# A change to a kernel

A Trainium2 kernel in raw Bass. Each change is traced through the code before it is run; then its result is given, and at the end why.

## The inputs

From the reference program:

~~~python
kernel_name = 'mk_metaformer_d1_conv_nchw1024_d4a4d3'
~~~

The reference program's inputs, by name, type and shape:

~~~text
x: float32 [1, 1024, 64, 64]
L0_conv_log_A: float32 [64]
L0_conv_dt_w: float32 [1, 64]
L0_conv_dt_b: float32 [1]
L0_conv_ln_w: float32 [64, 64]
L0_conv_ln_b: float32 [64, 64]
L0_ffn_in_proj_w: float32 [4096, 1024]
L0_ffn_conv1d_w: float32 [2048, 1, 4]
L0_ffn_conv1d_bias: float32 [2048]
L0_ffn_x_proj_w: float32 [96, 2048]
L0_ffn_dt_proj_w: float32 [2048, 64]
L0_ffn_dt_proj_bias: float32 [2048]
L0_ffn_A_log: float32 [2048, 16]
L0_ffn_D: float32 [2048]
L0_ffn_conv1d_b_w: float32 [2048, 1, 4]
L0_ffn_conv1d_b_bias: float32 [2048]
L0_ffn_x_proj_b_w: float32 [96, 2048]
L0_ffn_dt_proj_b_w: float32 [2048, 64]
L0_ffn_dt_proj_b_bias: float32 [2048]
L0_ffn_A_b_log: float32 [2048, 16]
L0_ffn_D_b: float32 [2048]
L0_ffn_out_proj_w: float32 [1024, 2048]
~~~

## The kernel

This version passes the check below. Parts that the changes do not touch are left out, as marked.

~~~python
from contextlib import ExitStack
import concourse.bass as bass
from concourse import mybir
F32 = mybir.dt.float32
ALU = mybir.AluOpType
ACT = mybir.ActivationFunctionType
P = 128
C = 1024
HW = 4096
ROW = 64
NT = HW // P
KT = C // P
DI = 2048
DB = DI // P
NS = 16
R = 64
XO = R + 2 * NS
T = 512
NCH = HW // T
TB = T // P
TAPS = 4
HALO = TAPS - 1
G = 4
NG = NS // G
NOUT = 6
PN = [0, 3, 6, 9]
VN = [n for n in range(NS) if n not in PN]
NV, NP = len(VN), len(PN)
NW = 4
EPS_C, EPS_HW, EPS_T = 1e-6, 1e-5, 1e-5
FMAX = 3.4028234663852886e38
LOAD = 16
def ds(start, n):
    return bass.ds(start, n)
def hold(eng, sem, value, passed):
    eng.wait_ge(sem, value)
    eng.sem_inc(passed, 1)
class Scope:
    def __init__(self, nc, stage):
        self.nc, self.stage, self.stack, self.sems = nc, stage, ExitStack(), []
    def __enter__(self):
        self.stack.__enter__()
        return self
    def __exit__(self, *a):
        self.stack.__exit__(*a)
        if self.sems:
            self.nc.clear_and_free_semaphores(self.sems)
            self.nc.all_engine_barrier()
    def sb(self, name, shape):
        return self.stack.enter_context(self.nc.sbuf_tensor(f"{self.stage}_{name}", shape, F32))
    def ps(self, name, shape):
        return self.stack.enter_context(self.nc.psum_tensor(f"{self.stage}_{name}", shape, F32))
    def sem(self, name):
        self.sems.append(self.nc.alloc_semaphore(f"{self.stage}_{name}"))
        return self.sems[-1]
    def block(self):
        return self.stack.enter_context(self.nc.Block())
def stage_channel_norm(nc, passed, xn, ident, mean_w, mean_ps, x_d):
    NX = 3
    FULL, LEFT = NT // NX, NT % NX
    with Scope(nc, "n1") as sc:
# ... lines 62 to 74 left out
        @block.gpsimd
        def _(pool):
            nc.gpsimd.memset(ident[:], 0.0).then_inc(const_ready, 1)
            pool.wait_ge(const_ready, 1)
            nc.gpsimd.affine_select(out=ident[:], in_=ident[:], compare_op=ALU.not_equal, fill=1.0, base=0,
                                    pattern=[[-1, P]], channel_multiplier=1).then_inc(const_ready, 1)
            nc.gpsimd.memset(mean_w[:], 1.0 / HW).then_inc(const_ready, 1)
            nc.gpsimd.memset(zero[:], 0.0).then_inc(const_ready, 1)
        @block.sync
        def _(sp):
            for i in range(NX):
                sp.dma_start(xin[:, i], x_v[:, :, i * P:(i + 1) * P]).then_inc(x_loaded[i], LOAD)
            def reload(j, i):
                sp.wait_ge(transposed, j * NX + i + 1)
                sp.dma_start(xin[:, i], x_v[:, :, ds(j * (NX * P) + (NX + i) * P, P)]).then_inc(x_loaded[i], LOAD)
            with sp.Fori(0, FULL - 1) as j:
                for i in range(NX):
                    reload(j, i)
            for i in range(LEFT):
                reload(FULL - 1, i)
# ... lines 95 to 99 left out
            def transpose(j, i):
                pe.wait_ge(x_loaded[i], (j + 1) * LOAD)
                pe.wait_ge(normalised, j * NX + i + 1)
                for k in range(KT):
                    last = nc.tensor.matmul(xt[:, i, k * P:(k + 1) * P], xin[:, i, k], ident[:], is_transpose=True,
                                            start=(k % 4 == 0), stop=(k % 4 == 3))
                last.then_inc(transposed, 1)
            def add_to_mean(j, i):
                pe.wait_ge(normalised, j * NX + i + NX + 1)
                for h in range(2):
                    nc.tensor.matmul(mean_ps[:, h * 512:(h + 1) * 512], mean_w[:],
                                     xn[:, ds(j * (NX * C) + i * C + h * 512, 512)], start=False, stop=False)
# ... lines 112 to 122 left out
        def _(dve):
            def statistics(j, i):
                dve.wait_ge(transposed, j * NX + i + 1)
                for h in range(2):
                    last = nc.vector.bn_stats(stats[:, i, h], xt[:, i, h * 512:(h + 1) * 512])
                last.then_inc(chain, 1)
                hold(dve, chain, j * (2 * NX) + i * 2 + 1, passed)
                nc.vector.bn_aggr(mv[:, i], stats[:, i].rearrange("p a b -> p (a b)")).then_inc(chain, 1)
                dve.wait_ge(chain, j * (2 * NX) + i * 2 + 2)
                nc.vector.tensor_scalar(mv[:, i, 1:2], mv[:, i, 1:2], EPS_C, None, ALU.add).then_inc(var_ready, 1)
            def normalise(j, i):
                dve.wait_ge(std_ready, j * NX + i + 1)
                nc.vector.reciprocal(rstd[:, i:i + 1], std[:, i:i + 1]).then_inc(inverted, 1)
                dve.wait_ge(inverted, j * NX + i + 1)
                nc.vector.tensor_scalar(xn[:, ds(j * (NX * C) + i * C, C)], xt[:, i], mv[:, i, 0:1],
                                        rstd[:, i:i + 1], ALU.subtract, ALU.mult).then_inc(normalised, 1)
            dve.sem_inc(normalised, NX)
            statistics(0, 0)
# ... lines 141 to 149 left out
        def _(act):
            def root(j, i):
                act.wait_ge(var_ready, j * NX + i + 1)
                nc.scalar.activation(std[:, i:i + 1], mv[:, i, 1:2], ACT.Sqrt).then_inc(std_ready, 1)
            with act.Fori(0, FULL) as j:
                for i in range(NX):
                    root(j, i)
            for i in range(LEFT):
                root(FULL, i)
def stage_pixel_variance(nc, xn, mean_w, mean_ps, rstd2):
    with Scope(nc, "n2") as sc:
# ... lines 161 to 166 left out
        @block.gpsimd
        def _(pool):
            nc.gpsimd.memset(zero[:], 0.0).then_inc(zero_ready, 1)
        @block.vector
        def _(dve):
            with dve.Fori(0, NT) as t:
                nc.vector.tensor_tensor(xn[:, ds(t * C, C)], xn[:, ds(t * C, C)], mean_ps[:],
                                        ALU.subtract).then_inc(centred, 1)
            dve.wait_ge(var_done, 1)
            nc.vector.tensor_scalar(rstd2[:], var_ps[:], EPS_HW, None, ALU.add).then_inc(chain, 1)
            dve.wait_ge(chain, 2)
            nc.vector.reciprocal(rstd2[:], rstd2[:]).then_inc(chain, 1)
        @block.scalar
        def _(act):
            with act.Fori(0, NT // 2) as j:
                for s in range(2):
                    act.wait_ge(zero_ready, 1)
                    act.wait_ge(summed, j * 2 + s + 1)
                    act.wait_ge(centred, j * 2 + s + 1)
                    nc.scalar.activation(sq[:, s], xn[:, ds(j * (2 * C) + s * C, C)], ACT.Square).then_inc(squared, 1)
            act.wait_ge(chain, 1)
            nc.scalar.activation(rstd2[:], rstd2[:], ACT.Sqrt).then_inc(chain, 1)
        @block.tensor
        def _(pe):
# ... lines 191 to 203 left out
            last.then_inc(var_done, 1)
def stage_channel_scan(nc, passed, xn, ident, rstd2, mv, x_d, lnw_d, lnb_d, dtw_d, dtb_d, loga_d):
    with Scope(nc, "n3") as sc:
        lnw, lnb, aneg = sc.sb("lnw", [P, NT]), sc.sb("lnb", [P, NT]), sc.sb("aneg", [P, NT])
# ... lines 208 to 219 left out
        sp_done, decay_done, scan_done = sc.sem("sp_done"), sc.sem("decay_done"), sc.sem("scan_done")
# ... lines 221 to 225 left out
        def _(sp):
            for dst, src in ((lnw, lnw_d), (lnb, lnb_d), (aneg, loga_d), (dtw, dtw_d), (dtb, dtb_d)):
                sp.dma_start(dst[:], src).then_inc(par_loaded, LOAD)
            for s in range(2):
                sp.dma_start(xin[:, s], x_v[:, :, s * P:(s + 1) * P]).then_inc(x_loaded[s], LOAD)
            with sp.Fori(0, NT // 2 - 1) as j:
                for s in range(2):
                    sp.wait_ge(transposed, j * 2 + s + 1)
                    sp.dma_start(xin[:, s], x_v[:, :, ds(j * (2 * P) + (2 + s) * P, P)]).then_inc(x_loaded[s], LOAD)
        @block.gpsimd
        def _(pool):
            with pool.Fori(0, NT) as t:
                nc.gpsimd.tensor_tensor(xn[:, ds(t * C, C)], xn[:, ds(t * C, C)], rstd2[:],
                                        ALU.mult).then_inc(scaled, 1)
        @block.vector
        def _(dve):
# ... lines 242 to 246 left out
            dve.wait_ge(setup, 3)
            nc.vector.tensor_scalar(row_w[:], row_w[:], dtw[:], None, ALU.mult).then_inc(setup, 1)
            dve.sem_inc(added, 2)
            def affine(j):
                for s in range(2):
                    dve.wait_ge(scaled, j * 2 + s + 1)
                    nc.vector.tensor_scalar(xn[:, ds(j * (2 * C) + s * C, C)], xn[:, ds(j * (2 * C) + s * C, C)],
                                            lnw[:, ds(j * 2 + s, 1)], lnb[:, ds(j * 2 + s, 1)],
                                            ALU.mult, ALU.add).then_inc(normed, 1)
            def relu(j):
                for s in range(2):
                    dve.wait_ge(dt_done, j * 2 + s + 1)
                    dve.wait_ge(decay_done, j * 2 + s + 1)
                    nc.vector.tensor_scalar(sp_[:, s], dt_ps[:, s], dtb[:], 0.0, ALU.add,
                                            ALU.max).then_inc(relu_done, 1)
            def add_log(j):
                for s in range(2):
                    dve.wait_ge(log_done, j * 2 + s + 1)
                    dve.wait_ge(relu_done, j * 2 + s + 1)
                    nc.vector.tensor_tensor(sp_[:, s], sp_[:, s], mag[:, s], ALU.add).then_inc(sp_done, 1)
            def scan(j):
                for s in range(2):
                    dve.wait_ge(decay_done, j * 2 + s + 3)
                    dve.wait_ge(added, j * 2 + s + 1)
                    nc.vector.tensor_tensor_scan(scanned[:, s], decay[:, s], xn[:, ds(j * (2 * C) + s * C, C)], 0.0,
                                                 ALU.mult, ALU.add).then_inc(scan_done, 1)
                for s in range(2):
                    dve.wait_ge(scan_done, j * 2 + s + 3)
                    dve.wait_ge(transposed, j * 2 + s + 1)
                    nc.vector.tensor_tensor(xn[:, ds(j * (2 * C) + s * C, C)], scanned[:, s], xt[:, s],
# ... lines 277 to 288 left out
            def step(j, before=True, after=True):
                if after:
                    affine(j + 1)
                relu(j)
                if before:
                    scan(j - 1)
                add_log(j)
# ... lines 296 to 302 left out
        def _(act):
            act.wait_ge(par_loaded, 5 * LOAD)
            nc.scalar.activation(aneg[:], aneg[:], ACT.Exp).then_inc(achain, 1)
            act.wait_ge(achain, 1)
            nc.scalar.mul(aneg[:], aneg[:], -1.0).then_inc(achain, 1)
# ... lines 308 to 310 left out
            with act.Fori(0, NT // 2) as j:
# ... lines 312 to 314 left out
                for s in range(2):
                    act.wait_ge(ab_done, j * 4 + s + 1)
                    nc.scalar.activation(mag[:, s], mag[:, s], ACT.Exp, scale=-1.0).then_inc(ab_done, 1)
                for s in range(2):
                    act.wait_ge(ab_done, j * 4 + s + 3)
                    nc.scalar.activation(mag[:, s], mag[:, s], ACT.Ln, bias=1.0).then_inc(log_done, 1)
                for s in range(2):
                    act.wait_ge(par_loaded, 5 * LOAD)
                    act.wait_ge(sp_done, j * 2 + s + 1)
                    act.wait_ge(scan_done, j * 2 + s + 1)
                    nc.scalar.activation(decay[:, s], sp_[:, s], ACT.Exp,
                                         scale=aneg[:, ds(j * 2 + s, 1)]).then_inc(decay_done, 1)
        @block.tensor
        def _(pe):
            def dt_rows(j, ahead):
                for s in range(2):
                    pe.wait_ge(normed, j * 2 + s + 1)
                    if ahead:
                        pe.wait_ge(ab_done, j * 4 - 4 + s + 1)
                    for h in range(2):
                        last = nc.tensor.matmul(dt_ps[:, s, h * 512:(h + 1) * 512], row_w[:],
                                                xn[:, ds(j * (2 * C) + s * C + h * 512, 512)], start=True, stop=True)
                    last.then_inc(dt_done, 1)
            def transpose(j):
                for s in range(2):
                    pe.wait_ge(x_loaded[s], (j + 1) * LOAD)
                    pe.wait_ge(added, j * 2 + s + 1)
                    for k in range(KT):
                        last = nc.tensor.matmul(xt[:, s, k * P:(k + 1) * P], xin[:, s, k], ident[:], is_transpose=True,
                                                start=(k % 4 == 0), stop=(k % 4 == 3))
                    last.then_inc(transposed, 1)
# ... lines 346 to 350 left out
            transpose(NT // 2 - 1)
def stage_token_norm(nc, xn, ident, mv, hnT_d, x1T_d, x_pad_d):
    with Scope(nc, "n4") as sc:
        rstd, nmr = sc.sb("rstd", [P, NT]), sc.sb("nmr", [P, NT])
# ... lines 355 to 368 left out
        @block.gpsimd
        def _(pool):
            nc.gpsimd.memset(zero[:], 0.0).then_inc(zero_ready, 1)
            with pool.Fori(0, NT // 2) as j:
                for s in range(2):
                    pool.wait_ge(x_t, j * 2 + s + 1)
                    nc.gpsimd.tensor_copy(xs[:, s], xn[:, ds(j * (2 * C) + s * C, C)]).then_inc(x_moved, 1)
        @block.vector
        def _(dve):
# ... lines 378 to 382 left out
            nc.vector.scalar_tensor_tensor(nmr[:], mv3[:, :, 0], -1.0, rstd[:], ALU.mult,
                                           ALU.mult).then_inc(stats_ready, 1)
            with dve.Fori(0, NT // 2) as j:
                for s in range(2):
# ... lines 387 to 390 left out
        def _(act):
# ... lines 392 to 394 left out
            with act.Fori(0, NT // 2) as j:
                for s in range(2):
                    act.wait_ge(stats_ready, 1)
                    act.wait_ge(hn_t, j * 2 + s + 1)
                    nc.scalar.activation(hn[:, s], xn[:, ds(j * (2 * C) + s * C, C)], ACT.Identity,
                                         bias=nmr[:, ds(j * 2 + s, 1)],
                                         scale=rstd[:, ds(j * 2 + s, 1)]).then_inc(normed, 1)
                for s in range(2):
                    act.wait_ge(hn_t, j * 2 + s + 3)
                    act.wait_ge(hn_stored[s], (j + 1) * LOAD)
                    nc.scalar.activation(hn_out[:, s], hn_ps[:, s], ACT.Copy).then_inc(hn_copied, 1)
        @block.tensor
        def _(pe):
# ... lines 408 to 444 left out
def stage_scan(nc, rev, ident, hnT_d, win_d, wx_d, wdt_d, convp_d, par_d, skip_d,
# ... lines 446 to 448 left out
    with Scope(nc, name) as sc:
        hn = sc.sb("hn", [P, KT, T])
        win = sc.sb("win", [P, 2, KT, P])
        diag = sc.sb("diag", [P, 2, TAPS, P])
        wx = sc.sb("wx", [P, 2, XO])
        convp = sc.sb("convp", [P, 2, TAPS + 1])
# ... lines 455 to 463 left out
        state = sc.sb("state", [P, DB * NS])
        aneg = sc.sb("aneg", [P, 2, NS])
        v = sc.sb("v", [P, T])
        mag = sc.sb("mag", [P, T])
        delta, u, du, ud = (sc.sb(n, [P, 2, T]) for n in ("delta", "u", "du", "ud"))
        w = sc.sb("w", [P, NW, G, T])
        hc = sc.sb("hc", [P, NOUT, T])
        hs, hp = sc.sb("hs", [P, NP, T]), sc.sb("hp", [P, NP, T])
        y_out = sc.sb("y_out", [P, 2, TB, P])
        da = sc.ps("da", [P, 3, T])
        h = sc.ps("h", [P, 2, T])
        yT = sc.ps("yT", [P, TB, P])
        proj_ps = sc.ps("proj_ps", [P, T])
        misc = sc.ps("misc", [P, T])
        names = ("setup", "hn_loaded", "diag_done", "in_mm", "in_copied", "conv_mm", "xc_copied", "proj_mm",
                 "proj_closed", "proj_copied", "bc_stored", "dt_mm", "dt_read", "v_done", "abs_exp", "ln_done",
                 "aneg_step", "pre_step", "du_done", "ud_done", "exp_done", "w_done", "scan_done", "hc_done", "h_saved",
                 "hc_used", "hp_done", "hp_used", "yT_copied", "stored", "passed")
        S = {n: sc.sem(n) for n in names}
        b_loaded, c_loaded = [sc.sem(f"b_loaded{g}") for g in range(NG)], [sc.sem(f"c_loaded{g}") for g in range(NG)]
        a_in, p_in, b_in, win_in = ([sc.sem(f"{n}{s}") for s in range(2)] for n in ("a_in", "p_in", "b_in", "win_in"))
        NA = 3
        NPL = 3
        NB = 1
        SCR = 4 * NW - 3
        def t0(k):
            return (NCH - 1) * T - k * T if rev else k * T
        def col(k):
            return t0(k) + HALO
        def flip(ap):
            return ap[:, ::-1] if rev else ap
        last_col = 0 if rev else T - 1
        def h_slot(n):
            if n in PN:
                return hs[:, PN.index(n)]
            return h[:, VN.index(n) % 2]
        def state_at(j, s, end, n):
            if end and s == 1:
                return state[:, n:n + 1]
            return state[:, ds(j * (2 * NS) + (s + 1) * NS + n, 1)]
        def state_before(j, s, n):
            return state[:, ds(j * (2 * NS) + s * NS + n, 1)]
        x_at = 0 if rev else HALO
        tap_at = [HALO - k if rev else k for k in range(TAPS)]
        def chunks(eng, pair, between, prologue):
            prologue()
            with eng.Fori(0, DB // 2) as j:
                pair(eng, j, j, a=True, b=False)
            between()
            with eng.Fori(0, NCH - 1) as k:
                with eng.Fori(0, DB // 2 - 1) as j:
                    pair(eng, k * (DB // 2) + j, j, a=True, b=True, k=k)
                pair(eng, k * (DB // 2) + DB // 2 - 1, DB // 2 - 1, a=True, b=True, k=k, end=True)
            with eng.Fori(0, DB // 2 - 1) as j:
                pair(eng, (NCH - 1) * (DB // 2) + j, j, a=False, b=True, k=NCH - 1)
            pair(eng, NCH * (DB // 2) - 1, DB // 2 - 1, a=False, b=True, k=NCH - 1, end=True)
        def a_pair(m, b):
            return m + DB // 2 if b else m
        LATE = 5
        IN, IN2, CONV, PROJ = 2, 7, 9, 15
        POOL_AT = [5, 9, 10, 15]
# ... lines 525 to 530 left out
        def _(sp):
            def load_win(s, db):
                sp.dma_start(win[:, s], win_d[ds(db, 1)].rearrange("o p k d -> (o p) k d")).then_inc(win_in[s], LOAD)
            def load_hn(k):
                sp.dma_start(hn[:], hnT_d.rearrange("(k p) t -> p k t", p=P)[:, :, ds(t0(k), T)]
                             ).then_inc(S["hn_loaded"], LOAD)
            def load_a(s, db, k, with_win=True):
                if first and with_win:
                    load_win(s, db)
                if first:
                    halo = x[:, s, T:T + HALO]
                    sp.dma_start(halo, x_pad_d[ds(db * P, P), ds(col(k) + T, HALO)]).then_inc(a_in[s], LOAD)
                else:
                    sp.dma_start(x[:, s], x_pad_d[ds(db * P, P), ds(t0(k), T + HALO)]).then_inc(a_in[s], LOAD)
                sp.dma_start(wx[:, s], wx_d[ds(db, 1)].rearrange("o p k -> (o p) k")).then_inc(a_in[s], LOAD)
                sp.dma_start(convp[:, s], convp_d[ds(db, 1)].rearrange("o p k -> (o p) k")).then_inc(a_in[s], LOAD)
            def load_p(s, u_, db):
                sp.dma_start(wdt[:, s], wdt_d[ds(db, 1)].rearrange("o p k -> (o p) k")).then_inc(p_in[s], LOAD)
                sp.dma_start(par[:, s], par_d[ds(db, 1)].rearrange("o p k -> (o p) k")).then_inc(p_in[s], LOAD)
                sp.dma_start(xc[:, s], xc_d[ds(u_, 1)].rearrange("o p k -> (o p) k")).then_inc(p_in[s], LOAD)
            def load_b(s, u_, db):
                sp.dma_start(skip[:, s], skip_d[ds(db, 1)].rearrange("o p k -> (o p) k")).then_inc(b_in[s], LOAD)
                if not first:
                    load_win(s, db)
            def broadcast(k, ub=None, hn_chunk=None):
                hold(sp, S["proj_copied"], k + 1, S["passed"])
                sp.dma_start(bc_d[ds(k, 1)].rearrange("o n t -> (o n) t"), proj[R:XO, :]).then_inc(S["bc_stored"], LOAD)
                hold(sp, S["bc_stored"], k * LOAD + LOAD, S["passed"])
                for c, g in ((0, 0), (0, 1), (1, 0), (0, 2), (1, 1), (0, 3), (1, 2), (1, 3)):
                    if hn_chunk is not None and (c, g) == (0, 2):
                        load_hn(hn_chunk)
                    if ub is not None and c == 0:
                        hold(sp, S["w_done"], ub * NS + g * G + G, S["passed"])
                    elif ub is not None:
                        in_v, in_p = (sum(n < (g + 1) * G for n in ns) for ns in (VN, PN))
                        hold(sp, S["hc_done"], ub * NV + in_v + 2, S["passed"])
                        hold(sp, S["hp_done"], ub * NP + in_p + NP, S["passed"])
                    dst, sem = ((bcast_b, b_loaded), (bcast_c, c_loaded))[c]
                    src = bc_d[ds(k, 1)][:, c * NS + g * G:c * NS + (g + 1) * G].rearrange("o n t -> (o n) t")
                    sp.dma_start(dst[:, g * G:(g + 1) * G], src.partition_broadcast(P)).then_inc(sem[g], LOAD)
            def pair(eng, m, j, a, b, k=None, end=False, more=True):
                n = stores[a, b]
                ma = a_pair(m, b)
                ka = 0 if not b else k + 1
                start = base[a, b] + (m * (2 * n) if b and a or not b else (m - (NCH - 1) * (DB // 2)) * (2 * n))
                for s in range(2):
                    if not b and first and not end:
                        hold(sp, S["in_mm"], ma * 2 + s + 1, S["passed"])
                        load_win(s, j * 2 + s + 2)
                for s in range(2):
                    db = j * 2 + s
                    ua, ub = ma * 2 + s, m * 2 + s
                    db2 = s if end else db + 2
                    nxt2 = b and (a or not end)
                    if nxt2:
                        hold(sp, S["pre_step"], ub * 2 + 2, S["passed"])
                        load_p(s, ub + 2, db2)
                    if b:
                        hold(sp, S["yT_copied"], ub + 1, S["passed"])
                        sp.dma_start(yT_d[ds(ub, 1)].rearrange("o p t d -> (o p) t d"),
                                     y_out[:, 1 - s]).then_inc(S["stored"], LOAD)
                    if a:
                        if first:
                            hold(sp, S["in_copied"], ua + 3, S["passed"])
                            sp.dma_start(x_pad_d[ds(db * P, P), ds(col(ka), T)],
                                         x[:, s, x_at:x_at + T]).then_inc(S["stored"], LOAD)
                    if a and b and end and s == 0 and (more or not first):
                        hold(sp, S["in_mm"], (ua if first else ub) + 2, S["passed"])
                        load_hn(k + 2 if first else k + 1)
                    if a:
                        hold(sp, S["xc_copied"], ua + 3, S["passed"])
                        sp.dma_start(xc_d[ds(ua, 1)].rearrange("o p k -> (o p) k"),
                                     xc_out[:, s]).then_inc(S["stored"], LOAD)
                    if a and b and end and s == 1:
                        broadcast(k + 1, ub)
                    if b:
                        if not first:
                            hold(sp, S["in_copied"], ub + 3, S["passed"])
                            sp.dma_start(z_d[ds(db * P, P), ds(t0(k), T)],
                                         z_out[:, s]).then_inc(S["stored"], LOAD)
                    hold(sp, S["stored"], start * LOAD + (s + 1) * n * LOAD, S["passed"])
                    if a:
                        hold(sp, S["proj_mm"], ua + 1, S["passed"])
                    if b:
                        hold(sp, S["exp_done"], ub * NS + (2 * NS + 1), S["passed"])
                        hold(sp, S["ud_done"], ub + 3, S["passed"])
                    if nxt2 and a and (more or not end):
                        load_a(s, db2, ka + 1 if end else ka)
                    if nxt2:
                        load_b(s, ub + 2, db2)
            def between():
                for s in range(2):
                    load_p(s, s, s)
                for s in range(2):
                    load_b(s, s, s)
                broadcast(0, hn_chunk=1 if first else 0)
                for s in range(2):
                    load_a(s, s, 1)
# ... lines 629 to 650 left out
        def _(pe):
            def dt_matmul(s, loads):
                pe.wait_ge(p_in[s], loads)
                nc.tensor.matmul(misc[:], wdt[:, s], proj[0:R, :], start=True, stop=True).then_inc(S["dt_mm"], 1)
            def in_proj(s, ma, m, chunk_loads, i0, i1, bank=misc[:]):
                if i0 == 0:
                    pe.wait_ge(win_in[s], (ma + 1 if first else m + 1) * LOAD)
                    pe.wait_ge(S["hn_loaded"], chunk_loads)
                for i in range(i0, i1):
                    last = nc.tensor.matmul(bank, win[:, s, i], hn[:, i], start=(i == 0), stop=(i == KT - 1))
                if i1 == KT:
                    last.then_inc(S["in_mm"], 1)
            def convolution(s, ma, bank=misc[:]):
                pe.wait_ge(S["diag_done"], ma * (2 * TAPS) + s * TAPS + TAPS)
                if first:
                    pe.wait_ge(S["in_copied"], ma * 2 + s + 3)
                else:
                    pe.wait_ge(a_in[s], (ma + 1) * (NA * LOAD))
                for i in range(TAPS):
                    last = nc.tensor.matmul(bank, diag[:, s, i], x[:, s, tap_at[i]:tap_at[i] + T], start=(i == 0),
                                            stop=(i == TAPS - 1))
                last.then_inc(S["conv_mm"], 1)
            def projection(s, ma):
                pe.wait_ge(S["xc_copied"], ma * 2 + s + 3)
                nc.tensor.matmul(proj_ps[0:XO, :], wx[:, s], xc_out[:, s], start=False,
                                 stop=False).then_inc(S["proj_mm"], 1)
            def open_projection():
                nc.tensor.matmul(proj_ps[0:XO, :], zero[:, 0:XO], zero[:], start=True, stop=False)
            def close_projection():
                nc.tensor.matmul(proj_ps[0:XO, :], zero[:, 0:XO], zero[:], start=False,
                                 stop=True).then_inc(S["proj_closed"], 1)
            def pair(eng, m, j, a, b, k=None, end=False):
# ... lines 683 to 694 left out
                for s in range(2):
# ... lines 696 to 702 left out
                    for n in range(NS):
# ... lines 704 to 732 left out
                            projection(1, ma)
                            close_projection()
                        if n == NS - 1:
                            pe.wait_ge(S["ud_done"], ub + 3)
                            for tb in range(TB):
                                nc.tensor.matmul(yT[:, tb], ud[:, s, tb * P:(tb + 1) * P], ident[:],
                                                 is_transpose=True, start=False, stop=False)
                        if n in VN:
                            i = VN.index(n)
                            pe.wait_ge(S["hc_done"], m * (2 * NV) + s * NV + i + 3)
                            if i == 0:
                                pe.wait_ge(S["yT_copied"], ub + 1)
                            for tb in range(TB):
                                last = nc.tensor.matmul(yT[:, tb], hc[:, (s * NV + i) % NOUT, tb * P:(tb + 1) * P],
                                                        ident[:], is_transpose=True, start=(i == 0 and tb == 0),
                                                        stop=False)
                            last.then_inc(S["hc_used"], 1)
                        if n in POOL_AT:
                            i = POOL_AT.index(n)
                            pe.wait_ge(S["hp_done"], m * (2 * NP) + s * NP + i + 1 + NP)
                            for tb in range(TB):
# ... lines 754 to 757 left out
            def between():
                close_projection()
                pe.wait_ge(S["proj_copied"], 1)
                dt_matmul(0, NPL * LOAD)
                open_projection()
            def prologue():
                pe.sem_inc(S["hc_used"], NOUT)
                pe.sem_inc(S["hp_used"], NP)
                pe.sem_inc(S["conv_mm"], 2)
                pe.wait_ge(S["setup"], 3)
                open_projection()
# ... lines 769 to 771 left out
        def _(act):
            def dt_read(s, b_p1):
                act.wait_ge(S["dt_mm"], b_p1)
                nc.scalar.activation(v[:], misc[:], ACT.Identity, bias=par[:, s, 0:1]).then_inc(S["dt_read"], 1)
            def softplus_tail(s, b_p1, step):
                if step == 0:
                    act.wait_ge(S["v_done"], b_p1)
                    nc.scalar.activation(mag[:], v[:], ACT.Abs, bias=par[:, s, 0:1]).then_inc(S["abs_exp"], 1)
                    nc.scalar.activation(v[:], v[:], ACT.Relu, bias=par[:, s, 0:1]).then_inc(S["abs_exp"], 1)
                elif step == 1:
                    nc.scalar.activation(aneg[:, s], par[:, s, 1:1 + NS], ACT.Exp).then_inc(S["aneg_step"], 1)
                    act.wait_ge(S["abs_exp"], b_p1 * 3 - 1)
                    nc.scalar.activation(mag[:], mag[:], ACT.Exp, scale=-1.0).then_inc(S["abs_exp"], 1)
                    act.wait_ge(S["aneg_step"], b_p1 * 2 - 1)
                    nc.scalar.mul(aneg[:, s], aneg[:, s], -1.0).then_inc(S["aneg_step"], 1)
                elif step == 2:
                    act.wait_ge(S["abs_exp"], b_p1 * 3)
                    nc.scalar.activation(mag[:], mag[:], ACT.Ln, bias=1.0).then_inc(S["ln_done"], 1)
            def in_copy(s, ma, m, bank=misc[:]):
                act.wait_ge(S["in_mm"], (ma if first else m) * 2 + s + 1)
                if first:
                    act.wait_ge(a_in[s], (ma + 1) * (NA * LOAD))
                    out = x[:, s, x_at:x_at + T]
                else:
                    act.wait_ge(b_in[s], (m + 1) * (NB * LOAD))
                    out = z_out[:, s]
                nc.scalar.activation(out, bank, ACT.Copy).then_inc(S["in_copied"], 1)
            def xc_copy(s, ma, bank=misc[:]):
                act.wait_ge(a_in[s], (ma + 1) * (NA * LOAD))
                act.wait_ge(S["conv_mm"], ma * 2 + s + 3)
                nc.scalar.activation(xc_out[:, s], bank, ACT.Identity,
                                     bias=convp[:, s, TAPS:TAPS + 1]).then_inc(S["xc_copied"], 1)
            def proj_copy(chunk):
                act.wait_ge(S["proj_closed"], chunk + 1)
                nc.scalar.activation(proj[:], proj_ps[0:XO, :], ACT.Copy).then_inc(S["proj_copied"], 1)
            def yT_copy(s, b):
                act.wait_ge(S["hp_used"], b * NP + NP)
                nc.scalar.activation(y_out[:, s], yT[:], ACT.Copy).then_inc(S["yT_copied"], 1)
            def diagonal(s, ma):
                act.wait_ge(a_in[s], (ma + 1) * (NA * LOAD))
                act.wait_ge(S["conv_mm"], ma * 2 + s + 1)
                for i in range(TAPS):
                    nc.scalar.activation(diag[:, s, i], ident[:], ACT.Copy,
                                         scale=convp[:, s, i:i + 1]).then_inc(S["diag_done"], 1)
            def save(j, s, end, n):
                if n < 3:
                    nc.scalar.activation(state_before(j, s, NS - 3 + n), h_slot(NS - 3 + n)[:, last_col:last_col + 1],
                                         ACT.Copy).then_inc(S["h_saved"], 1)
                else:
                    nc.scalar.activation(state_at(j, s, end, n - 3), h_slot(n - 3)[:, last_col:last_col + 1],
                                         ACT.Copy).then_inc(S["h_saved"], 1)
            def pair(eng, m, j, a, b, k=None, end=False):
                ma = a_pair(m, b)
                if not b:
                    for s in range(2):
                        diagonal(s, ma)
                        if first:
                            in_copy(s, ma, m, h[:, s])
                    for s in range(2):
                        xc_copy(s, ma, da[:, s])
                    return
                for s in range(2):
                    nxt = a or not (end and s == 1)
                    late = a and end and s == 1
                    with_in = a or not first
                    read_at, ln_steps = (9, (11, 12, 13)) if late else (4, (6, 7, 8))
                    for n in range(NS):
                        act.wait_ge(S["scan_done"], m * 32 + (s * 16 + n - (1 if s == 0 and n < 2 else 2) + SCR))
                        save(j, s, end, n)
                        if n == 0:
                            act.wait_ge(S["pre_step"], m * 4 + s * 2 + 2)
                            act.wait_ge(S["aneg_step"], m * 4 + s * 2 + 2)
                            act.wait_ge(b_in[s], (m + 1) * (NB * LOAD))
                        nc.scalar.activation(da[:, (s * NS + n) % 3], delta[:, s], ACT.Exp,
                                             scale=aneg[:, s, n:n + 1]).then_inc(S["exp_done"], 1)
                        if n == 3:
                            yT_copy(1 - s, m * 2 + s)
                        if n == 10:
                            nc.scalar.activation(ud[:, s], u[:, s], ACT.Copy,
                                                 scale=skip[:, s]).then_inc(S["ud_done"], 1)
                        if nxt and n == read_at:
                            act.wait_ge(p_in[1 - s], (m + s) * (NPL * LOAD) + NPL * LOAD)
                            dt_read(1 - s, m * 2 + s + 2)
                        if nxt and n in ln_steps:
                            softplus_tail(1 - s, m * 2 + s + 2, ln_steps.index(n))
                        if a and n == 5 and not late:
                            diagonal(s, ma)
                        if a and end and s == 0 and n == 12:
                            diagonal(1, ma)
                        if with_in and not (end and s == 1) and n == 9:
                            in_copy(s, ma, m)
                        if with_in and end and s == 0 and n == 14:
                            in_copy(1, ma, m)
                        if a and not end and n == 14:
                            xc_copy(s, ma)
                        if late and n == 2:
                            xc_copy(0, ma)
                        if late and n == 5:
                            xc_copy(1, ma)
                        if late and n == 7:
                            proj_copy(k + 1)
            def between():
                proj_copy(0)
                act.wait_ge(p_in[0], NPL * LOAD)
                act.wait_ge(S["setup"], 4)
                dt_read(0, 1)
                for step in range(3):
                    softplus_tail(0, 1, step)
            def prologue():
                act.sem_inc(S["in_copied"], 2)
                act.sem_inc(S["xc_copied"], 2)
                act.sem_inc(S["exp_done"], NS + 1)
                act.sem_inc(S["ud_done"], 2)
                act.wait_ge(S["setup"], 3)
# ... lines 886 to 889 left out
        def _(pool):
            def clip_v(b):
                hold(pool, S["dt_read"], b + 1, S["passed"])
                nc.gpsimd.tensor_scalar(v[:], v[:], 1e-5, 1.0, ALU.max, ALU.min).then_inc(S["v_done"], 1)
            def scan_input(s, b, p_loads):
                pool.wait_ge(p_in[s], p_loads)
                hold(pool, S["ud_done"], b + 1, S["passed"])
                nc.gpsimd.tensor_scalar(u[:, s], xc[:, s], 10.0, -10.0, ALU.min, ALU.max).then_inc(S["pre_step"], 1)
                pool.wait_ge(S["ln_done"], b + 1)
                pool.wait_ge(S["abs_exp"], b * 3 + 3)
                pool.wait_ge(S["exp_done"], b * NS + 1)
                nc.gpsimd.tensor_tensor(delta[:, s], v[:], mag[:], ALU.add).then_inc(S["pre_step"], 1)
                pool.wait_ge(S["pre_step"], b * 2 + 2)
                nc.gpsimd.tensor_tensor(du[:, s], delta[:, s], u[:, s], ALU.mult).then_inc(S["du_done"], 1)
            def weigh_b(s, b, g, chunk, single=False):
                pool.wait_ge(S["du_done"], b + 1)
                pool.wait_ge(b_loaded[g], chunk * LOAD + LOAD)
                pool.wait_ge(S["scan_done"], b * NS + (g * G + G - NW * G + SCR))
                if single:
                    for i in range(G):
                        nc.gpsimd.tensor_tensor(w[:, g, i], du[:, s], bcast_b[:, g * G + i],
                                                ALU.mult).then_inc(S["w_done"], 1)
                else:
                    nc.gpsimd.tensor_tensor(w[:, g], du[:, s].unsqueeze(1).to_broadcast([P, G, T]),
                                            bcast_b[:, g * G:(g + 1) * G], ALU.mult).then_inc(S["w_done"], G)
            def weigh_c(b, i, chunk):
                n = PN[i]
                pool.wait_ge(c_loaded[n // G], chunk * LOAD + LOAD)
                pool.wait_ge(S["scan_done"], b * NS + (n + 1 + SCR))
                pool.wait_ge(S["hp_used"], b * NP + i + 1)
                nc.gpsimd.tensor_tensor(hp[:, i], hs[:, i], bcast_c[:, n], ALU.mult).then_inc(S["hp_done"], 1)
            def pair(eng, m, j, a, b, k=None, end=False):
                if not b:
                    return
                for s in range(2):
                    ub = m * 2 + s
                    nxt = a or not (end and s == 1)
                    late = a and end and s == 1
                    k2 = k + 1 if late else k
                    p_loads = (m + s) * (NPL * LOAD) + NPL * LOAD
                    weigh_b(s, ub, 2, k)
                    if nxt and not late:
                        clip_v(ub + 1)
                    weigh_c(ub, 0, k)
                    weigh_b(s, ub, 3, k)
                    weigh_c(ub, 1, k)
                    weigh_c(ub, 2, k)
                    if late:
                        clip_v(ub + 1)
                        weigh_c(ub, 3, k)
                    if nxt:
                        scan_input(1 - s, ub + 1, p_loads)
                        weigh_b(1 - s, ub + 1, 0, k2, single=late)
                    if not late:
                        weigh_c(ub, 3, k)
                    if nxt:
                        weigh_b(1 - s, ub + 1, 1, k2)
            def between():
                clip_v(0)
                scan_input(0, 0, NPL * LOAD)
                weigh_b(0, 0, 0, 0, single=True)
                weigh_b(0, 0, 1, 0)
            def prologue():
                pool.sem_inc(S["hp_done"], NP)
                nc.gpsimd.memset(zero[:], 0.0).then_inc(S["setup"], 1)
                nc.gpsimd.memset(state[:], 0.0).then_inc(S["setup"], 1)
            chunks(pool, pair, between, prologue)
        @block.vector
        def _(dve):
            def slot_free(b, n):
                if n in PN:
                    dve.wait_ge(S["hp_done"], b * NP + (PN.index(n) + 1))
                else:
                    dve.wait_ge(S["hc_done"], b * NV + VN.index(n) + 1)
            def pair(eng, m, j, a, b, k=None, end=False):
                ma = a_pair(m, b)
                for s in range(2):
                    if not b:
                        continue
                    def scan(n):
                        p = s * NS + n
                        dve.wait_ge(S["exp_done"], m * 32 + (p + 1 + NS + 1))
                        if n < G or n % G == 0:
                            dve.wait_ge(S["w_done"], m * 32 + (s * 16 + (n + 1 if n < G else n + G)))
                        slot_free(m * 2 + s, n)
                        nc.vector.tensor_tensor_scan(flip(h_slot(n)), flip(da[:, p % 3]),
                                                     flip(w[:, n // G, n % G]),
                                                     state_at(j, s, end, n), ALU.mult,
                                                     ALU.add).then_inc(S["scan_done"], 1)
                    def weigh(n):
                        p, i = s * NS + n, s * NV + VN.index(n)
                        dve.wait_ge(c_loaded[n // G], k * LOAD + LOAD)
                        dve.wait_ge(S["scan_done"], m * 32 + p + 1 + SCR)
                        dve.wait_ge(S["hc_used"], m * (2 * NV) + i + 1)
                        if a or not end or s == 0 or n < NS - 3:
                            dve.wait_ge(S["h_saved"], m * (2 * NS) + (s * NS + n + 4))
                        nc.vector.tensor_tensor(hc[:, i % NOUT], h_slot(n), bcast_c[:, n],
                                                ALU.mult).then_inc(S["hc_done"], 1)
                    for n in range(NS):
                        scan(n)
                        if n - 1 in VN:
                            weigh(n - 1)
                    weigh(NS - 1)
            def between():
                dve.wait_ge(S["setup"], 3)
                dve.wait_ge(S["proj_copied"], 1)
                nc.vector.memset(h[:], 0.0).then_inc(S["setup"], 1)
            def prologue():
                dve.sem_inc(S["scan_done"], SCR)
                dve.sem_inc(S["hc_done"], 2)
                nc.vector.memset(yT[:], 0.0).then_inc(S["setup"], 1)
            chunks(dve, pair, between, prologue)
def stage_out(nc, passed, ident, yf_d, yb_d, z_d, wout_d, x1T_d, out_d):
    with Scope(nc, "out") as sc:
        wout = sc.sb("wout", [P, KT, DB, P])
        yg = sc.sb("yg", [P, 2, DB, T])
        yf, yb = sc.sb("yf", [P, 2, T]), sc.sb("yb", [P, 2, T])
        z, sz = sc.sb("z", [P, 2, T]), sc.sb("sz", [P, 2, T])
        x1 = sc.sb("x1", [P, 2, T])
# ... lines 1009 to 1016 left out
        STEPS = 6
        block = sc.block()
        def chunks(eng, prepare, project, ahead=0):
            def step(c, g, q):
                q2 = q + ahead
                if q2 < KT:
                    prepare(c + 1, 1 - g, q2)
                elif not (isinstance(c, int) and c + 2 == NCH):
                    prepare(c + 2, g, q2 - KT)
                project(c, g, q)
            for q in range(KT):
                prepare(0, 0, q)
            for q in range(ahead):
                prepare(1, 1, q)
            with eng.Fori(0, NCH // 2 - 1) as i:
                for g in range(2):
                    for q in range(KT):
                        step(i * 2 + g, g, q)
            for q in range(KT):
                step(NCH - 2, 0, q)
            for q in range(KT):
                project(NCH - 1, 1, q)
# ... lines 1039 to 1042 left out
            def prepare(c, g, q):
                for s in range(2):
                    db = 2 * q + s
                    hold(sp, gated, c * DB + db + 1, passed)
                    sp.dma_start(yf[:, s], yf_d[ds(c * DB + db + 1, 1)].rearrange("o p t d -> (o p) (t d)")
                                 ).then_inc(y_loaded[s], LOAD)
                    sp.dma_start(yb[:, s], yb_d[ds((NCH - 1) * DB + db + 1 - c * DB, 1)]
                                 .rearrange("o p t d -> (o p) (t d)")).then_inc(y_loaded[s], LOAD)
                    sp.dma_start(z[:, s], z_d[db * P:(db + 1) * P, ds(c * T, T)]).then_inc(y_loaded[s], LOAD)
                if isinstance(c, int) and c == 0:
                    sp.dma_start(wout[:, q], wout_d[q]).then_inc(w_loaded, LOAD)
            def project(c, g, q):
                s = q % 2
                hold(sp, o_done, c * KT + q + 1, passed)
                sp.dma_start(x1[:, s], x1T_d[q * P:(q + 1) * P, ds(c * T, T)]).then_inc(x_loaded[s], LOAD)
                hold(sp, o_done, c * KT + q + 3, passed)
                sp.dma_start(out_d[q * P:(q + 1) * P, ds(c * T, T)], o[:, s]).then_inc(o_stored[s], LOAD)
# ... lines 1060 to 1062 left out
        @block.gpsimd
        def _(pool):
            nc.gpsimd.memset(zero[:], 0.0).then_inc(const_ready, 1)
            nc.gpsimd.memset(one[:], 1.0).then_inc(const_ready, 1)
            nc.gpsimd.memset(minus[:], -1.0).then_inc(const_ready, 1)
            def prepare(c, g, q):
                for s in range(2):
                    pool.wait_ge(y_loaded[s], c * (KT * 3 * LOAD) + (q + 1) * 3 * LOAD)
                    nc.gpsimd.tensor_tensor(yf[:, s], yf[:, s], yb[:, s], ALU.add).then_inc(summed, 1)
            chunks(pool, prepare, lambda c, g, q: None)
        @block.scalar
        def _(act):
            def prepare(c, g, q):
                for s in range(2):
                    act.wait_ge(y_loaded[s], c * (KT * 3 * LOAD) + (q + 1) * 3 * LOAD)
                    nc.scalar.activation(sz[:, s], z[:, s], ACT.Silu).then_inc(silu_done, 1)
            chunks(act, prepare, lambda c, g, q: None)
        @block.tensor
        def _(pe):
            def prepare(c, g, q):
                for s in range(2):
                    u = 2 * q + s
                    pe.wait_ge(summed, c * DB + u + 1)
                    pe.wait_ge(gated, c * DB + u + 1)
                    for tb in range(TB):
                        last = nc.tensor.matmul(yt_ps[:, s, tb * P:(tb + 1) * P], yf[:, s, tb * P:(tb + 1) * P],
                                                ident[:], is_transpose=True, start=(tb == 0), stop=(tb == TB - 1))
                    last.then_inc(yt_done, 1)
            def project(c, g, q):
                if q == 0:
                    pe.wait_ge(w_loaded, KT * LOAD)
                    pe.wait_ge(gated, c * DB + DB + 2)
                pe.wait_ge(o_read, c * KT + q + 1)
                for b in range(DB):
                    last = nc.tensor.matmul(o_ps[:, q % 2], wout[:, q, b], yg[:, g, b], start=(b == 0),
                                            stop=(b == DB - 1))
                last.then_inc(o_mm, 1)
            chunks(pe, prepare, project)
        @block.vector
        def _(dve):
# ... lines 1103 to 1106 left out
            def prepare(c, g, q):
                for s in range(2):
                    u = 2 * q + s
                    dve.wait_ge(yt_done, c * DB + u + 1)
                    dve.wait_ge(silu_done, c * DB + u + 1)
                    nc.vector.tensor_tensor(yg[:, g, u], yt_ps[:, s], sz[:, s], ALU.mult).then_inc(gated, 1)
            def project(c, g, q):
                s = q % 2
                def after(step):
                    hold(dve, o_step, c * (KT * STEPS) + (q * STEPS + step), passed)
# ... lines 1117 to 1133 left out
def metaformer(nc, x, dt_w, dt_b, log_a, ln_w, ln_b, winx, winz, wout, wx, wdt, convp, par, skip, out):
    def scratch(name, shape):
        return nc.dram_tensor(name, shape, F32).ap()
# ... lines 1137 to 1142 left out
        ident = top.sb("ident", [P, P])
        passed = top.sem("passed")
# ... lines 1145 to 1160 left out
def kernel(**inputs):
# ... lines 1162 to 1165 left out
    def tiles(a, n):
        return a.reshape(n, P, a.shape[1] // P, P).transpose(0, 3, 2, 1)
    def per_block(*cols):
        return np.concatenate([c.reshape(DB, P, -1) for c in cols], axis=2)
# ... lines 1170 to 1189 left out
    ap = {n: nc.dram_tensor(n, a.shape, F32, kind="ExternalInput").ap() for n, a in arrays.items()}
    out = nc.dram_tensor("out", (C, HW), F32, kind="ExternalOutput").ap()
# ... lines 1192 to 1197 left out
~~~

## The check

Each version is built for the chip and then run in the instruction-level simulator with its race detector on. The run must end, and the outputs must be finite and agree with the reference within bounds. A version can fail by a data race, a semaphore race, a deadlock, NaN or inf, wrong values, a read of memory that it has not written, or a refusal by the build. The simulator fills memory that was never written with NaN and refuses most reads of bytes that still belong to an earlier tile. The race detector takes semaphore waits and drains, with what follows from them, as order. Queue order serves between TensorE's matmuls and transposes, except in the row-tile case below; on another engine it does not order a compute instruction's write after an earlier compute instruction's read, whatever the distance. It also counts as data races, when nothing orders them, two engines on one PSUM bank and 32-partition quadrant, reads included; two matmuls from different row tiles of one tiling mode into one bank and quadrant; and two Pool instructions in which different Q7 cores both read or both write the same 16 partitions, the cores being counted from each operand's start partition. A wait on an engine's compute instruction covers its earlier compute instructions. Most reads of SBUF or PSUM bytes last written under another tensor's name are refused, padding included.

## Change 1, to the kernel above

~~~diff
--- before.py
+++ after.py
@@ -470,8 +470,8 @@
         hc = sc.sb("hc", [P, NOUT, T])
         hs, hp = sc.sb("hs", [P, NP, T]), sc.sb("hp", [P, NP, T])
         y_out = sc.sb("y_out", [P, 2, TB, P])
-        da = sc.ps("da", [P, 3, T])
-        h = sc.ps("h", [P, 2, T])
+        da = sc.ps("da", [P, 2, T])
+        h = sc.ps("h", [P, 3, T])
         yT = sc.ps("yT", [P, TB, P])
         proj_ps = sc.ps("proj_ps", [P, T])
         misc = sc.ps("misc", [P, T])
@@ -496,7 +496,7 @@
         def h_slot(n):
             if n in PN:
                 return hs[:, PN.index(n)]
-            return h[:, VN.index(n) % 2]
+            return h[:, VN.index(n) % 3]
         def state_at(j, s, end, n):
             if end and s == 1:
                 return state[:, n:n + 1]
@@ -563,7 +563,7 @@
                         hold(sp, S["w_done"], ub * NS + g * G + G, S["passed"])
                     elif ub is not None:
                         in_v, in_p = (sum(n < (g + 1) * G for n in ns) for ns in (VN, PN))
-                        hold(sp, S["hc_done"], ub * NV + in_v + 2, S["passed"])
+                        hold(sp, S["hc_done"], ub * NV + in_v + 3, S["passed"])
                         hold(sp, S["hp_done"], ub * NP + in_p + NP, S["passed"])
                     dst, sem = ((bcast_b, b_loaded), (bcast_c, c_loaded))[c]
                     src = bc_d[ds(k, 1)][:, c * NS + g * G:c * NS + (g + 1) * G].rearrange("o n t -> (o n) t")
@@ -739,7 +739,7 @@
                                                  is_transpose=True, start=False, stop=False)
                         if n in VN:
                             i = VN.index(n)
-                            pe.wait_ge(S["hc_done"], m * (2 * NV) + s * NV + i + 3)
+                            pe.wait_ge(S["hc_done"], m * (2 * NV) + s * NV + i + 4)
                             if i == 0:
                                 pe.wait_ge(S["yT_copied"], ub + 1)
                             for tb in range(TB):
@@ -836,13 +836,13 @@
                     with_in = a or not first
                     read_at, ln_steps = (9, (11, 12, 13)) if late else (4, (6, 7, 8))
                     for n in range(NS):
-                        act.wait_ge(S["scan_done"], m * 32 + (s * 16 + n - (1 if s == 0 and n < 2 else 2) + SCR))
+                        act.wait_ge(S["scan_done"], m * 32 + (s * 16 + n - 1 + SCR))
                         save(j, s, end, n)
                         if n == 0:
                             act.wait_ge(S["pre_step"], m * 4 + s * 2 + 2)
                             act.wait_ge(S["aneg_step"], m * 4 + s * 2 + 2)
                             act.wait_ge(b_in[s], (m + 1) * (NB * LOAD))
-                        nc.scalar.activation(da[:, (s * NS + n) % 3], delta[:, s], ACT.Exp,
+                        nc.scalar.activation(da[:, n % 2], delta[:, s], ACT.Exp,
                                              scale=aneg[:, s, n:n + 1]).then_inc(S["exp_done"], 1)
                         if n == 3:
                             yT_copy(1 - s, m * 2 + s)
@@ -972,7 +972,7 @@
                         if n < G or n % G == 0:
                             dve.wait_ge(S["w_done"], m * 32 + (s * 16 + (n + 1 if n < G else n + G)))
                         slot_free(m * 2 + s, n)
-                        nc.vector.tensor_tensor_scan(flip(h_slot(n)), flip(da[:, p % 3]),
+                        nc.vector.tensor_tensor_scan(flip(h_slot(n)), flip(da[:, n % 2]),
                                                      flip(w[:, n // G, n % G]),
                                                      state_at(j, s, end, n), ALU.mult,
                                                      ALU.add).then_inc(S["scan_done"], 1)
@@ -996,7 +996,7 @@
                 nc.vector.memset(h[:], 0.0).then_inc(S["setup"], 1)
             def prologue():
                 dve.sem_inc(S["scan_done"], SCR)
-                dve.sem_inc(S["hc_done"], 2)
+                dve.sem_inc(S["hc_done"], 3)
                 nc.vector.memset(yT[:], 0.0).then_inc(S["setup"], 1)
             chunks(dve, pair, between, prologue)
 def stage_out(nc, passed, ident, yf_d, yb_d, z_d, wout_d, x1T_d, out_d):
~~~

### Trace

1. The hunks, in order.
   - PSUM tensors: `da` goes from 3 banks to 2 and `h` from 2 to 3. Each `[P, T]` slice of fp32 is 2048 bytes, which is one bank.
   - `h_slot`: the slot of a VN state is now `VN.index(n) % 3`.
   - sync `broadcast`: the `hc_done` threshold rises from +2 to +3.
   - PE transposes of `hc`: the `hc_done` threshold rises from +3 to +4.
   - ScalarE `pair`: the `scan_done` threshold becomes uniformly `s*16 + n - 1 + SCR`, and exp writes `da[:, n % 2]`.
   - VectorE `scan`: it reads `da[:, n % 2]`.
   - VectorE prologue: `hc_done` is seeded with 3 in place of 2.

2. Does PSUM still fit? The banks are da 2, h 3, yT 1, proj_ps 1 and misc 1, eight in all. The Trainium skill's PSUM page gives 8 banks per partition. The start-up passes use `h[:, s]` and `da[:, s]` with s in 0, 1, and both still exist. This closes.

3. Is the third `h` bank written before it is read? VN is 1,2,4,5,7,8,10,11,12,13,14,15, with slots 0,1,2,0,1,2,0,1,2,0,1,2. The first saves read states 13, 14 and 15, which are slots 0, 1 and 2. `nc.vector.memset(h[:], 0.0)` covers all three banks, and `act.wait_ge(S["setup"], 4)` in ScalarE `between` comes ahead of the first pair. NV = 12 is a multiple of 3, so the rotation continues across blocks. This closes.

4. Does the new `hc_done` seed free a slot at the right time? `slot_free` waits for `b*NV + VN.index(n) + 1`. With seed 3 and i = 3 (n = 5, slot 0), the wait is for 4, so one weigh has finished, namely i = 0, the previous user of slot 0. For i = 0 in block 1 the wait is 13, so ten weighs have finished, the last being i = 9 (n = 13, slot 0). The rotation is right.

5. Do the readers of `hc_done` match? PE waits for i + 4, which is 3 + (i + 1), so weigh i has finished. Sync waits for `ub*NV + in_v + 3`, so in_v weighs have finished. Both shifts equal the seed's shift. Parts of PE `pair` are left out, so nothing is claimed of them.

6. Is the write after read on `da` ordered? Exp p writes slot p % 2, last read by scan p - 2. Since 16 and 32 are even, `n % 2` equals p % 2 across blocks. `SCR` is 13, and ScalarE waits for 13 + p - 1, meaning p - 1 scans finished, the last being p - 2. Scan p - 1, which may still run, reads the other bank. Scan p waits for `exp_done` at p + 1 + 17 against a seed of `NS + 1` = 17, so exp p has finished. No race or bank conflict arises here. The old exception for s = 0, n < 2 came from 32 % 3 = 2 and is no longer needed for slot order.

7. The same wait stands ahead of `save(j, s, end, n)` on ScalarE, so it also holds back the save. Each save adds 1 to `h_saved`, so the save of state n is made at position n + 3 of the stream and brings the count to n + 4. VectorE `weigh(n)` waits for `m * (2 * NS) + (s * NS + n + 4)`, exactly that save. Can this close a cycle inside a block? The order on VectorE is scan(n), weigh(n - 1). Take n = 4: weigh(4) waits for 8 saves, so for the save at position 7. That save waits for 13 + 6, which is six scans, the last being scan(5). Scan(5) stands ahead of weigh(4) in the queue. No cycle arises mid-block.

8. The block's end differs. There the code runs scan(15), weigh(14), then `weigh(NS - 1)` after the loop, and only afterwards scan(0) of the next block. For m = 0, s = 0:
   - weigh(13) needs `h_saved` 17, the save at s = 1, n = 0. Its threshold is 16 + 0 - 1 + 13 = 28, which is 15 scans, and scans 0 to 14 have finished before weigh(13). It is met.
   - weigh(14) needs 18, the save at n = 1. Its threshold is 29, which is 16 scans, and scan(15) precedes weigh(14). It is met.
   - weigh(15) needs 19, the save at n = 2. Its threshold is 16 + 2 - 1 + 13 = 30, which is 17 scans. The seventeenth is scan(0) of s = 1.

9. Can `scan_done` reach 30 otherwise? The printed increments are the seed of 13 and one per scan, so after scan(15) it is 29. Scan(0) of s = 1 stands behind weigh(15) on VectorE, and a blocked wait there stops what follows. ScalarE has 18 saves finished and waits for 30 before the nineteenth, which weigh(15) needs. In the passing version the n = 2 threshold was 16 + 2 - 2 + 13 = 29, which was met after scan(15).

10. Does the guard skip that wait? `if a or not end or s == 0 or n < NS - 3` is true because s = 0. Could `h_saved` be seeded? The printed ScalarE prologue seeds `in_copied`, `xc_copied`, `exp_done` and `ud_done`, not `h_saved`. The +4 is also the exact count of the matching save from a zero start. Four lines after that prologue are left out and are not guessed at.

11. Is the point reached? Exp 16 and exp 17 wait for 28 and 29 and can issue. The Pool inputs `weigh_b` wait on `scan_done` at values such as 0 + 16 + 0 - 16 + 13 = 13 for the next block's first group, and none asks for an earlier release that step 9 blocks. Nothing printed stops VectorE ahead of weigh(15) of the first block.

12. The slot arithmetic, banks and `hc_done` shifts all close. The fault is a wait cycle: VectorE weigh(15) needs the third save of the next block, and that save needs the scan queued behind weigh(15). It does not depend on timing and is met at the end of the first d-block of the first scan stage. The forecast is a deadlock there, with no race seen ahead of it.

Verdict before the run: it deadlocks (chance of passing: 3 in 100).

### Result

The version deadlocked.

~~~text
DeadlockException: Deadlock detected!
simulate(): machine quiescent with 14 timeline(s) still parked — deadlock:
  Core 0: DVE waits for ACT, ACT waits for DVE.
  The program has branches, so an instruction said to be still to come may never run.
  Core 0: DVE is stuck at I-6158 (TensorTensor, kernel.py:986): bwd_h_saved (Sem125) is 18 and must be >= 19. ACT I-3738 (Activation, kernel.py:818) adds 1 on each pass of its loop, and ACT is stuck in that loop at I-18549; 127 more instructions would add to it.
  Core 0: ACT is stuck at I-18549 (FusedRegOps, just before kernel.py:818): bwd_scan_done (Sem123) is 29 and must be >= 30. DVE I-5831 (TensorScalarPtr, kernel.py:975) adds 1 on each pass of its loop, and DVE is stuck in that loop at I-6158; 127 more instructions would add to it.
  Core 0: PE is stuck at I-2683 (Matmult, kernel.py:746): bwd_hc_done (Sem124) is 14 and must be >= 15. DVE I-5890 (TensorTensor, kernel.py:986) adds 1 on each pass of its loop, an
~~~

## Trying a fix

Steps 8 and 9 found this fault: DVE's weigh(15) lacks bwd_h_saved 19 (18 reached), and ACT lacks bwd_scan_done 30 (29 reached). PE at bwd_hc_done 14 only follows. The repair splits ACT's wait: n - 2 for the save, n - 1 for exp.

~~~diff
--- before.py
+++ after.py
@@ -837,6 +837,7 @@
                     read_at, ln_steps = (9, (11, 12, 13)) if late else (4, (6, 7, 8))
                     for n in range(NS):
+                        act.wait_ge(S["scan_done"], m * 32 + (s * 16 + n - 2 + SCR))
+                        save(j, s, end, n)
                         act.wait_ge(S["scan_done"], m * 32 + (s * 16 + n - 1 + SCR))
-                        save(j, s, end, n)
                         if n == 0:
                             act.wait_ge(S["pre_step"], m * 4 + s * 2 + 2)
~~~

The nineteenth save now waits for 29, which scan(15) supplies, so weigh(15) and then scan(0) of s = 1 can run. The save reads a state three positions back, and n - 2 covers its scan; exp keeps n - 1 for two `da` banks. The remaining risk is a second fault in the left-out PE lines, which the early deadlock may have hidden. The printed slots and counts close, so a pass is likely. Chance of passing: 88 in 100.

The patched version passed the check.

The run confirms the patch in the simulator; it was not run on a chip. It cures the fault. The save now stands ahead of the `n - 1` wait and needs only its own state's scan, while the exp keeps the order that two `da` banks need. By the code the added `n - 2` wait is surplus: at the first position it asks for 11, below the seed of 13, and at every later one for the count that the `n - 1` wait of the position before has already reached, 29 for the nineteenth save. Moving the save is what breaks the cycle; no run left the added wait out. The two `da` banks, three `h` banks and the shifted `hc_done` counts all stay, and no printed place needs the same mending. No run tested each hunk alone.

## Why change 1 failed

The deciding rule comes from the code: each of the two waits needs an increment queued behind the other. Before the change, three `da` banks let one threshold, mostly `n - 2`, serve both the save and the exp, and at n = 2 it asked for nothing past scan(15).

A chip would hang too (not run). The Trainium skill's TensorE page calls ScalarE and VectorE queues strict FIFO, and its page on debugging hangs lists unsatisfiable semaphore waits as a cause.

The trace in hindsight. The forecast was right, and steps 8 and 9 decided it.

Step 11 is false in one number: "0 + 16 + 0 - 16 + 13 = 13". For b = 1, g = 0 the code gives 16 + 0 + 4 - 16 + 13 = 17, since the `G` term was dropped. That value is still below 29, so its conclusion stands.

The failing run settles the doubt in step 10 over left-out prologue lines: `h_saved` stands at 18 after 18 saves, so it starts at zero. It also settles that VectorE reaches `weigh(15)` of the first block. The patched version ran past that point with the change's banks, slots and counts kept, and its pass bears out the conclusions of steps 4 to 6 in the simulator.

To carry over. When a wait is tightened, as here for a buffer that loses a bank, check what else follows that wait on the engine. Recount every such place, the block end included, where the other engine's next increment may stand behind a wait on that very work.
